# A change to a kernel

A Trainium2 kernel in Tile for eight cores. Each change is traced through the code before it is run; then its result is given, and at the end why.

## The inputs

From the reference program:

~~~python
kernel_name = 'mk_hybrid_d1_jaxref_r8_7ec2b7'
~~~

The reference program's inputs, by name, type and shape, before any split over the cores:

~~~text
L0_attn_a_x: bfloat16 [16, 512, 128]
L0_attn_a_W_qkv: bfloat16 [384, 128]
L0_attn_a_b_qkv: bfloat16 [384]
L0_attn_a_W_out: bfloat16 [128, 128]
L0_attn_a_b_out: bfloat16 [128]
L0_attn_a_W_gate: bfloat16 [128, 128]
L0_attn_a_b_gate: bfloat16 [128]
L0_attn_a_scale_gain: bfloat16 [11, 16]
L0_attn_a_W_qscale: bfloat16 [11, 8]
L0_attn_a_identity_bypass: bfloat16 [16]
L0_attn_b_A: bfloat16 [128, 128]
L0_attn_b_B: bfloat16 [128, 128]
L0_attn_b_C: bfloat16 [128, 128]
L0_attn_b_gamma: bfloat16 [128]
L0_attn_b_beta: bfloat16 [128]
L0_ffn_Wg: bfloat16 [8, 128]
L0_ffn_W1: bfloat16 [8, 128, 512]
L0_ffn_b1: bfloat16 [8, 512]
L0_ffn_W2: bfloat16 [8, 512, 128]
L0_ffn_b2: bfloat16 [8, 128]
~~~

## The kernel

This version passes the check below.

~~~python
import numpy as np
import concourse.bass as bass
import concourse.tile as tile
from concourse import mybir
from concourse.kernels.custom_comms.mesh import tile_mesh_allgather_device
F16 = mybir.dt.float16
BF = mybir.dt.bfloat16
F32 = mybir.dt.float32
AF = mybir.ActivationFunctionType
ALU = mybir.AluOpType
AX = mybir.AxisListType
PSUM = bass.MemoryType.PSUM
H, HD, NS = 16, 8, 11
D4 = [0.4829629131445341, 0.8365163037378079, 0.2241438680420134, -0.1294095225512604]
OFFS = [0] + [1 << j for j in range(9)] + [3 << j for j in range(8)]
OFFS = sorted(OFFS)
NO = len(OFFS)
L, NPH = 8, 4
SEAM_TOL = 2.0 ** -8
FORCE = 0
POOL_P = (8, 10, 12, 14, 16)
POOL_R = (3, 6, 9, 12, 15)
C = 512 // L
def input_shard_spec():
    return {"L0_attn_a_x": (("core_a", "core_b", "hbm"), None, None)}
def _coef():
    m = np.zeros((NS, H, NO, H), np.float32)
    for oi, o in enumerate(OFFS):
        for j in range(NS):
            for tau in (1, 2, 3):
                if (1 << j) * tau == o:
                    for h in range(H):
                        m[j, h, oi, h] += D4[tau]
    m = m.reshape(NS * H, NO * H)
    out = np.zeros((128, 2, NO * H), np.float32)
    out[:96, 0] = m[:96]
    out[:80, 1] = m[96:]
    return out
def _consts():
    p = np.arange(128)
    c = {}
    c["ident"] = np.eye(128)
    sel = np.zeros((128, 2, 32))
    for i in range(2):
        sel[p, i, i * 16 + p // 8] = 1
    c["sel"] = sel
    c["zsel"] = (np.arange(128)[:, None] % 16 == p[None, :] // 8) * 1.0
    z16 = (np.arange(128)[:, None] % 16 == np.arange(16)[None, :]) * 1.0
    c["zsel16"] = z16
    c["coef"] = _coef()
    c["tri"] = (p[:, None] < p[None, :]) * 1.0
    c["maskd"] = (p[:, None] // 8 == np.arange(16)[None, :]) * 1.0
    c["w8"] = np.tile(np.arange(8, 0, -1.0), (128, 4))
    c["e128"] = np.tile(np.arange(8) * 128.0, (128, 4))
    c["er0"] = (p[:, None] == 0) * np.tile(np.arange(8) * 128.0, 5)[None, :]
    c["er0b"] = np.tile(np.arange(8) * 128.0, (128, 1))
    row0 = np.zeros((128, 128))
    row0[0] = 1
    c["row0"] = row0
    rep = np.zeros((128, 96))
    rep[:16] = (np.arange(16)[:, None] == np.arange(96)[None, :] % 16)
    c["rep"] = rep
    oh = np.zeros((128, 8))
    for j in range(4):
        oh[32 * j + np.arange(8), np.arange(8)] = 1
    c["eye8"] = oh
    c["rep8"] = (np.arange(128)[:, None] == np.arange(128)[None, :] % 8) * 1.0
    offs, cols, parts = {}, 0, []
    for k, v in c.items():
        v = np.asarray(v, np.float16)
        offs[k] = (cols, v.shape[1:])
        v = v.reshape(128, -1)
        cols += v.shape[1]
        parts.append(v)
    return np.concatenate(parts, 1), offs
def kernel(tc: tile.TileContext, ins: dict, outs: list) -> None:
    nc = tc.nc
    I = {k[3:]: v[tuple(slice(None) for _ in v.shape)] for k, v in ins.items()}
    V, S, G, T = nc.vector, nc.scalar, nc.gpsimd, nc.tensor
    carr, coffs = _consts()
    p_ = np.arange(128)[:, None, None]
    cdram = nc.inline_tensor(carr, "cst16")
    bcarr = (p_ // 16 == np.arange(8)[None, :, None]) & (p_ % 16 == np.arange(128)[None, None, :] // 8)
    bcarr = bcarr.astype(np.float16).reshape(128, 1024)
    bcdram = nc.inline_tensor(bcarr, "cstbc")
    pcarr = (np.arange(128)[:, None] + 128.0 * np.arange(8)[None, :]).astype(np.float32)
    pcdram = nc.inline_tensor(pcarr, "cst32")
    from contextlib import ExitStack, nullcontext
    ctx = ExitStack()
    pool = ctx.enter_context(tc.tile_pool(name="main", bufs=1))
    ps = ctx.enter_context(tc.tile_pool(name="ps", bufs=4, space=PSUM))
    def sb(shape, dt, name, bufs=None, tag=None):
        if bufs:
            return pool.tile(shape, dt, name=name, tag=tag or name.rstrip("0123456789"), bufs=bufs)
        return pool.tile(shape, dt, name=name)
    cur = [0]
    def bank(name, shape=(128, 512), dt=F32):
        return ps.tile(list(shape), dt, name=name, tag=f"bk{cur[0]}")
    ncol = carr.shape[1]
    x0 = sb([128, 8, 128], BF, "x0")
    ct = sb([128, ncol], F16, "ct")
    wraw = sb([128, 8, 128], BF, "wraw")
    wgraw = sb([8, 128], BF, "wgraw")
    bqkv = sb([128, 4], BF, "bqkv")
    wqsT = sb([8, NS], BF, "wqsT")
    byp = sb([16, 1], BF, "byp")
    rows = sb([128, 176 + 128 + 1024], BF, "rows")
    b1 = sb([128, 512], BF, "b1")
    gb = sb([128, 2, 128], BF, "gb")
    pc32 = sb([128, 8], F32, "pc32")
    bcf = sb([128, 8, 128], F16, "bcf")
    W1 = sb([128, 8, 512], BF, "W1")
    W2 = sb([128, 8, 4, 128], BF, "W2")
    sgf = I["attn_a_scale_gain"].rearrange("s h -> (s h)").rearrange("(o n) -> o n", o=1)
    xv = I["attn_a_x"].rearrange("b (p t) d -> b p (t d)", p=128)
    V.memset(rows[:], 0.0)
    V.memset(b1[:], 0.0)
    nc.sync.dma_start(x0[:, 0:4, :].rearrange("p t d -> p (t d)"), xv[0])
    nc.scalar.dma_start(x0[:, 4:8, :].rearrange("p t d -> p (t d)"), xv[1])
    G.dma_start(ct[:, 0:128], cdram[:, 0:128])
    nc.sync.dma_start(wraw[:, 0:3, :], I["attn_a_W_qkv"].rearrange("(j p) d -> p j d", p=128))
    nc.scalar.dma_start(ct[:, 128:], cdram[:, 128:])
    G.dma_start(bqkv[:, 0:3], I["attn_a_b_qkv"].rearrange("(j p) -> p j", p=128))
    G.dma_start(wqsT[:], I["attn_a_W_qscale"].rearrange("s e -> e s"))
    nc.sync.dma_start(rows[0:1, 0:176], sgf)
    nc.sync.dma_start(byp[:], I["attn_a_identity_bypass"].rearrange("(p o) -> p o", o=1))
    nc.sync.dma_start(wraw[:, 3, :], I["attn_a_W_gate"])
    nc.scalar.dma_start(bqkv[:, 3:4], I["attn_a_b_gate"].rearrange("(p o) -> p o", o=1))
    G.dma_start(wraw[:, 4, :], I["attn_a_W_out"])
    nc.sync.dma_start(rows[0:1, 176:304], I["attn_a_b_out"].rearrange("(o n) -> o n", o=1))
    G.dma_start(wraw[:, 5, :], I["attn_b_A"])
    G.dma_start(wraw[:, 6, :], I["attn_b_B"])
    G.dma_start(wraw[:, 7, :], I["attn_b_C"])
    nc.sync.dma_start(bcf[:].rearrange("p a b -> p (a b)"), bcdram[:])
    nc.sync.dma_start(wgraw[:], I["ffn_Wg"])
    nc.sync.dma_start(pc32[:], pcdram[:])
    nc.sync.dma_start(W1[:], I["ffn_W1"].rearrange("e d h -> d e h"))
    for j in range(4):
        nc.sync.dma_start(b1[32 * j:32 * j + 8, :], I["ffn_b1"])
    nc.sync.dma_start(W2[:], I["ffn_W2"].rearrange("e (p c) d -> p e c d", p=128))
    nc.sync.dma_start(rows[0:1, 304:1328], I["ffn_b2"].rearrange("e d -> (e d)").rearrange("(o n) -> o n", o=1))
    nc.sync.dma_start(gb[:, 0, :], I["attn_b_gamma"].partition_broadcast(128))
    nc.sync.dma_start(gb[:, 1, :], I["attn_b_beta"].partition_broadcast(128))
    S.preload_act_table_set("natural_log_exp_and_others")
    def cst(k):
        o, shp = coffs[k]
        n = int(np.prod(shp))
        a = ct[:, o:o + n]
        if len(shp) == 2:
            a = a.rearrange("p (a b) -> p a b", a=shp[0])
        return a
    identb = sb([128, 128], BF, "identb")
    V.tensor_copy(identb[:], cst("ident"))
    ident = cst("ident")
    onest = sb([128, 128], F16, "onest")
    G.memset(onest[:], 1.0)
    iotat = sb([128, 1024], F16, "iotat")
    G.iota(iotat[:], pattern=[[1, 1024]], base=0, channel_multiplier=0, allow_small_or_imprecise_dtypes=True)
    WT = sb([128, 8, 128], BF, "WT")
    def wtr(lo, hi, name):
        wt_ps = ps.tile([128, 4, 128], BF, name=name, tag=f"bk{cur[0]}")
        for i in range(lo, hi):
            T.transpose(wt_ps[:, i - lo, :], wraw[:, i, :], identb[:])
        return wt_ps
    w_ = wtr(0, 3, "wt_a")
    V.tensor_copy(WT[:, 0:3, :], w_[:, 0:3, :])
    AT, CT = WT[:, 5, :], WT[:, 7, :]
    BTc = sb([128, 128], F16, "BTc")
    BT = BTc[:]
    bq32 = sb([128, 3], F32, "bq32")
    V.tensor_copy(bq32[:], bqkv[:, 0:3])
    wq_ps = bank("wq_ps", (128, NS))
    T.matmul(wq_ps[:], cst("rep8")[0:8, :], wqsT[:], start=True, stop=True)
    wqs = sb([128, NS], F32, "wqs")
    V.tensor_copy(wqs[:], wq_ps[:])
    wqblk = sb([128, NS, H], BF, "wqblk")
    V.tensor_tensor(wqblk[:], wqs[:].unsqueeze(2).to_broadcast([128, NS, H]),
                    cst("maskd").unsqueeze(1).to_broadcast([128, NS, H]), ALU.mult)
    sg32 = sb([128, 2], F32, "sg32")
    sgp = ps.tile([128, 2, 128], BF, name="sgp", tag=f"bk{cur[0]}")
    T.transpose(sgp[0:96, 0, :], rows[:, 0:96], identb[:])
    T.transpose(sgp[0:80, 1, :], rows[:, 96:176], identb[:])
    V.tensor_copy(sg32[0:96, 0:1], sgp[0:96, 0, 0:1])
    V.tensor_copy(sg32[0:80, 1:2], sgp[0:80, 1, 0:1])
    sp = sb([16, 4], F32, "sp")
    S.activation(sp[:, 0:1], byp[:], AF.Abs)
    S.activation(sp[:, 1:2], sp[:, 0:1], AF.Exp, scale=-1.0)
    S.activation(sp[:, 2:3], sp[:, 1:2], AF.Ln, bias=1.0)
    spf = sb([16, 1], F32, "spf")
    V.scalar_tensor_tensor(spf[:], byp[:], 0.0, sp[:, 2:3], ALU.max, ALU.add)
    rep32 = sb([16, 96], F32, "rep32")
    V.tensor_copy(rep32[:], cst("rep")[0:16, :])
    byp_ps = bank("byp_ps", (96, 1))
    T.matmul(byp_ps[:], rep32[:], spf[:], start=True, stop=True)
    bypc = sb([96, 1], F32, "bypc")
    V.tensor_scalar(bypc[:], byp_ps[:], float(D4[0]), None, ALU.add)
    coef = cst("coef")
    V.tensor_scalar(coef[0:96, 0, 0:16], cst("zsel16")[0:96, :], bypc[:], None, ALU.mult)
    V.tensor_scalar(coef[0:80, 1, 0:16], cst("zsel16")[0:80, :], bypc[0:80, :], None, ALU.mult)
    epst = sb([128, 1], F32, "epst")
    V.memset(epst[:], 1e-5)
    halfn = sb([128, 4], F32, "halfn")
    G.memset(halfn[:], -0.5)
    bg32 = sb([128, 1], F32, "bg32")
    slot1h = sb([128, 8, 128], F16, "slot1h")
    WgT = sb([128, 8], F16, "WgT")
    WgTb = sb([128, 8], F16, "WgTb")
    gh = sb([128, 2, 128], F16, "gh")
    flg = sb([128, 10], F32, "flg")
    thr = sb([128, 10], F32, "thr")
    V.memset(thr[:, 0:4], 128.0)
    V.memset(thr[:, 4:8], 512.0)
    V.memset(thr[:, 8:10], SEAM_TOL)
    def late_consts():
        w_ = wtr(3, 7, "wt_b")
        V.tensor_copy(WT[:, 3, :], w_[:, 0, :])
        V.tensor_scalar(WT[:, 4, :], w_[:, 1, :], 0.5, None, ALU.mult)
        V.tensor_copy(WT[:, 5:7, :], w_[:, 2:4, :])
        w_ = wtr(7, 8, "wt_c")
        V.tensor_copy(WT[:, 7, :], w_[:, 0, :])
        V.tensor_scalar(bg32[:], bqkv[:, 3:4], 0.5, None, ALU.mult)
        wg_ps = ps.tile([128, 8], BF, name="wg_ps", tag=f"bk{cur[0]}")
        T.transpose(wg_ps[:], wgraw[:], identb[0:8, 0:8])
        V.tensor_copy(WgTb[:], wg_ps[:])
        bm_ps = bank("bm_ps", (128, 128))
        T.matmul(bm_ps[:], onest[:], WT[:, 6, :], start=True, stop=True)
        V.scalar_tensor_tensor(BTc[:], bm_ps[:], -1.0 / 128, WT[:, 6, :], ALU.mult, ALU.add)
        wm_ps = bank("wm_ps", (128, 8))
        T.matmul(wm_ps[:], onest[:], WgTb[:], start=True, stop=True)
        V.scalar_tensor_tensor(WgT[:], wm_ps[:], -1.0 / 128, WgTb[:], ALU.mult, ALU.add)
        V.tensor_copy(gh[:], gb[:])
        G.tensor_copy(slot1h[:], cst("eye8").unsqueeze(2).to_broadcast([128, 8, 128]))
    def urgent(f):
        def g(*a, **k):
            with tc.high_priority():
                return f(*a, **k)
        return g
    def ln_stats(src_of_t, key, use_act, dt=F32):
        st = sb([128, 4, 6], F32, f"st{key}")
        mv = sb([128, 4, 2], F32, f"mv{key}")
        for t in range(4):
            V.bn_stats(st[:, t, :], src_of_t(t))
        for t in range(4):
            V.bn_aggr(mv[:, t, :], st[:, t, :])
        rs = sb([128, 4], dt, f"rs{key}")
        if use_act:
            S.activation(rs[:], mv[:, :, 1], AF.Ln, bias=epst[:])
            S.activation(rs[:], rs[:], AF.Exp, scale=-0.5)
        else:
            ve = sb([128, 4], F32, f"ve{key}")
            G.tensor_scalar(ve[:], mv[:, :, 1], 1e-5, None, ALU.add)
            G.tensor_tensor(rs[:], ve[:], halfn[:], ALU.pow)
        return mv, rs
    def ln(src_of_t, key, b, use_act=False, want_T=True):
        mv, rs = ln_stats(src_of_t, key, use_act)
        xn = sb([128, 4, 128], F16, f"xn{key}", bufs=2, tag=f"xn{b}")
        for t in range(4):
            V.tensor_scalar(xn[:, t, :], src_of_t(t), mv[:, t, 0:1], rs[:, t:t + 1], ALU.subtract, ALU.mult)
        if not want_T:
            return xn, None
        tp = ps.tile([128, 4, 128], F16, name=f"tp{key}", tag=f"bk{cur[0]}")
        for t in range(4):
            T.transpose(tp[:, t, :], xn[:, t, :], ident)
        xnT = sb([128, 512], F16, f"xnT{key}", bufs=2, tag=f"xnT{b}")
        S.copy(xnT[:].rearrange("d (p t) -> d t p", t=4), tp[:])
        return xn, xnT
    pall = [[sb([128, 512], F16, f"p{b}_{oi}") for oi in range(NO)] for b in range(2)]
    for b in range(2):
        for oi, o in enumerate(OFFS):
            if o:
                G.memset(pall[b][oi][:, 0:o], 0.0)
    last_exp = [None]
    def attn_front(b):
        xin = x0[:, 4 * b:4 * b + 4, :]
        xn, xnT = ln(lambda t: xin[:, t, :], f"a{b}", b, use_act=True)
        xnf = xnT[:]
        qkv = []
        for j in range(3):
            pj = bank(f"qkv{b}{j}")
            T.matmul(pj[:], WT[:, j, :], xnf, start=True, stop=True)
            s = sb([128, 512], F16, f"qkvs{b}_{j}")
            if j == 0:
                V.tensor_scalar(s[:], pj[:], bq32[:, j:j + 1], None, ALU.add)
            else:
                S.activation(s[:], pj[:], AF.Identity, bias=bq32[:, j:j + 1])
            qkv.append(s)
        q, k, v = qkv
        negm = sb([128, 4, H], BF, f"negm{b}")
        wqf = wqblk[:].rearrange("p s h -> p (s h)")
        for i in range(2):
            lt = bank(f"lt{b}{i}")
            for u in range(2):
                t = 2 * i + u
                T.matmul(lt[:, u * 256:u * 256 + 176], q[:, t::4], wqf, start=True, stop=False)
                T.matmul(lt[:, u * 256:u * 256 + 176], cst("row0"), rows[:, 0:176], start=False, stop=True)
            src = lt[:].rearrange("p (u c) -> p u c", u=2)[:, :, 0:176].rearrange("p u (s h) -> p u h s", s=NS)
            V.tensor_reduce(negm[:, 2 * i:2 * i + 2, :], src, AX.X, ALU.max, negate=True)
        negr = sb([128, 4, 6, H], BF, f"negr{b}")
        V.tensor_copy(negr[:], negm[:].unsqueeze(2).to_broadcast([128, 4, 6, H]))
        es = []
        for hf, (n, s0, ns) in enumerate(((96, 0, 6), (80, 6, 5))):
            ep = bank(f"ep{b}{hf}", (n, 512))
            T.matmul(ep[:], wqf[:, s0 * 16:(s0 + ns) * 16], q[:], start=True, stop=False)
            for t in range(4):
                T.matmul(ep[:, t::4],
                         negr[:, t, 0:ns, :].rearrange("p s h -> p (s h)"), ident,
                         start=False, stop=(t == 3))
            e = sb([n, 512], F16, f"e{b}_{hf}")
            S.activation(e[:], ep[:], AF.Exp, bias=sg32[0:n, hf:hf + 1])
            es.append(e)
        zb = bank(f"zb{b}")
        T.matmul(zb[:], cst("zsel")[0:96, :], es[0][:], start=True, stop=False)
        T.matmul(zb[:], cst("zsel")[0:80, :], es[1][:], start=False, stop=True)
        lz = sb([128, 512], F32, f"lz{b}", bufs=1)
        S.activation(lz[:], zb[:], AF.Ln)
        rz = sb([128, 512], F16, f"rz{b}")
        last_exp[0] = S.activation(rz[:], lz[:], AF.Exp, scale=-1.0)
        qp = sb([128, 512], F16, f"qp{b}")
        V.tensor_tensor(qp[:], q[:], rz[:], ALU.mult)
        av = []
        for g in range(3):
            m = min(128, NO * H - g * 128)
            ap_ = bank(f"ap{b}{g}", (m, 512))
            T.matmul(ap_[:], coef[0:96, 0, g * 128:g * 128 + m], es[0][:], start=True, stop=False)
            T.matmul(ap_[:], coef[0:80, 1, g * 128:g * 128 + m], es[1][:], start=False, stop=True)
            a = sb([m, 512], F16, f"a{b}_{g}")
            S.copy(a[:], ap_[:])
            av.append(a)
        return xin, xnf, qp, k, v, av
    def attn_bulk(b, st_, gl):
        xin, xnf, qp, k, v, av = st_
        def products(g):
            for oi in range(8 * g, min(8 * g + 8, NO)):
                o = OFFS[oi]
                eng = G if oi in POOL_P else V
                eng.tensor_tensor(pall[b][oi][:, o:], qp[:, o:], k[:, 0:512 - o], ALU.mult)
        @urgent
        def sums(g):
            idxs = list(range(8 * g, min(8 * g + 8, NO)))
            m = len(idxs) * 16
            sp_ = bank(f"S{b}{g}", (m, 512))
            for i in range(2):
                for j in range((len(idxs) + 1) // 2):
                    T.matmul(sp_[32 * j:32 * j + 32, :], cst("sel")[:, i, :], pall[b][idxs[2 * j + i]][:],
                             start=(i == 0), stop=(i == 1))
            V.tensor_tensor(av[g][:], sp_[:], av[g][:], ALU.mult)
        cur[0] = 1
        acc = bank(f"acc{b}")
        cur[0] = b
        def spread(oi):
            o, g, n_ = OFFS[oi], oi // 8, oi % 8
            m = 128 if g < 2 else 32
            wp = bank(f"w{b}{oi}")
            T.matmul(wp[:, o:], bcf[0:m, n_, :], av[g][:, o:], start=True, stop=True)
            ws = sb([128, 512], F16, f"ws{b}_{oi}", bufs=4, tag=f"ws{b}")
            S.copy(ws[:, o:], wp[:, o:])
            r = sb([128, 512], F16, f"r{b}_{oi}", bufs=4, tag=f"r{b}")
            eng = G if oi in POOL_R else V
            eng.tensor_tensor(r[:, o:], ws[:, o:], v[:, 0:512 - o], ALU.mult)
            return r
        def gather_in(oi, r):
            o = OFFS[oi]
            T.matmul(acc[:, o:], ident, r[:, o:], start=(oi == 0), stop=(oi == NO - 1))
        products(0)
        sums(0)
        products(1)
        sums(1)
        products(2)
        rs_ = {}
        for oi in range(NO + 2):
            if oi == 4:
                sums(2)
            if oi < NO:
                rs_[oi] = spread(oi)
            if oi >= 2:
                gather_in(oi - 2, rs_[oi - 2])
        if b == 0:
            late_consts()
        with tc.high_priority():
            gt = bank(f"gt{b}")
            T.matmul(gt[:], WT[:, 3, :], xnf, start=True, stop=True)
            th = sb([128, 512], F16, f"th{b}")
            with tc.issue_after(gl.ins):
                S.activation(th[:], gt[:], AF.Tanh, bias=bg32[:], scale=0.5)
            gd = sb([128, 512], F16, f"gd{b}")
            V.scalar_tensor_tensor(gd[:], th[:], 1.0, acc[:], ALU.add, ALU.mult)
            op = bank(f"op{b}")
            opv = op[:].rearrange("p (t n) -> p t n", t=4)
            for t in range(4):
                T.matmul(opv[:, t, :], gd[:, t::4], WT[:, 4, :], start=True, stop=False)
                T.matmul(opv[:, t, :], cst("row0"), rows[:, 176:304], start=False, stop=True)
            x1 = sb([128, 4, 128], F16, f"x1_{b}")
            V.tensor_tensor(x1[:], opv, xin, ALU.add)
        return x1
    @urgent
    def gate(b, x, key, fi):
        slow = fi is None
        tp = ps.tile([128, 4, 128], F16, name=f"tx{key}", tag=f"bk{b}")
        for t in range(4):
            T.transpose(tp[:, t, :], x[:, t, :], ident)
        xT = sb([128, 4, 128], F16, f"xT{key}", bufs=1, tag=f"xT{b}")
        S.copy(xT[:], tp[:])
        lg = bank(f"lg{key}", (128, 32))
        for t in range(4):
            T.matmul(lg[:, t * 8:t * 8 + 8], xT[:, t, :], WgT[:], start=True, stop=True)
        lgv = lg[:].rearrange("p (t e) -> p t e", t=4)
        mx = sb([128, 4], F32, f"mx{key}", bufs=1, tag=f"mx{b}")
        V.tensor_reduce(mx[:], lgv, AX.X, ALU.max)
        oh = sb([128, 4, 8], F16, f"oh{key}", bufs=1, tag=f"oh{b}")
        V.tensor_tensor(oh[:], lgv, mx[:].unsqueeze(2).to_broadcast([128, 4, 8]), ALU.is_equal)
        if slow:
            w8 = cst("w8").rearrange("p (t e) -> p t e", t=4)
            V.tensor_tensor(oh[:], oh[:], w8, ALU.mult)
            m2 = sb([128, 4], F16, f"m2{key}", bufs=1, tag=f"m2{b}")
            V.tensor_reduce(m2[:], oh[:], AX.X, ALU.max)
            V.tensor_tensor(oh[:], oh[:], m2[:].unsqueeze(2).to_broadcast([128, 4, 8]), ALU.is_equal)
        rk = bank(f"rk{key}", (128, 40))
        rkv = rk[:].rearrange("p (t e) -> p t e", e=8)
        if slow:
            T.matmul(rk[:, 0:32], cst("tri"), oh[:].rearrange("p t e -> p (t e)"), start=True, stop=False)
        else:
            T.matmul(rk[:], cst("row0"), cst("er0"), start=True, stop=False)
            T.matmul(rk[:, 0:32], cst("tri"), oh[:].rearrange("p t e -> p (t e)"), start=False, stop=False)
        nt = 4 if slow else 5
        for t in range(nt - 1):
            T.matmul(rkv[:, t + 1:nt, :], onest[:], oh[:, t, :].unsqueeze(1).to_broadcast([128, nt - 1 - t, 8]),
                     start=False, stop=(t == nt - 2))
        kf = sb([128, 4], F32, f"kf{key}", bufs=1, tag=f"kf{b}")
        pen = sb([128, 32], F32, f"pen{key}", bufs=1, tag=f"pen{b}")
        penv = pen[:].rearrange("p (t e) -> p t e", t=4)
        V.tensor_tensor(penv, rkv[:, 0:4, :], oh[:], ALU.mult)
        V.tensor_reduce(kf[:], penv, AX.X, ALU.add)
        if not slow:
            return kf, rkv
        es = sb([128, 4], F32, f"es{key}", bufs=1, tag=f"es{b}")
        V.tensor_tensor(penv, cst("e128").rearrange("p (t e) -> p t e", t=4), oh[:], ALU.mult)
        V.tensor_reduce(es[:], penv, AX.X, ALU.add)
        return kf, es
    def load_flags(b, rkv, key, fi):
        cn = sb([128, 8], F32, f"cn{key}", bufs=1, tag=f"cn{b}")
        V.tensor_tensor(cn[:], rkv[:, 4, :], cst("er0b"), ALU.subtract)
        V.tensor_reduce(flg[:, fi:fi + 1], cn[:], AX.X, ALU.max)
        V.tensor_reduce(flg[:, 4 + fi:5 + fi], cn[:], AX.X, ALU.add)
    @urgent
    def centred(b, x, key):
        mv, rs = ln_stats(lambda t: x[:, t, :], key, False)
        xc = sb([128, 4, 128], F16, f"xc{key}", bufs=2, tag=f"xn{b}")
        for t in range(4):
            V.tensor_scalar(xc[:, t, :], x[:, t, :], mv[:, t, 0:1], None, ALU.subtract)
        return xc, rs
    def ffn_in(b, xn, rs, kf, key, dest=None):
        kh = sb([128, 4], F16, f"kh{key}", bufs=1, tag=f"kh{b}")
        V.tensor_copy(kh[:], kf[:])
        Pm = []
        for t in range(4):
            p_ = sb([128, 1024], F16, f"Pm{key}{t}", bufs=4, tag=f"Pm{b}")
            V.tensor_scalar(p_[:], iotat[:], kf[:, t:t + 1], rs[:, t:t + 1], ALU.is_equal, ALU.mult)
            Pm.append(p_)
        xg = sb([128, 1024], F16, f"xg{key}", bufs=1, tag=f"xg{b}")
        for hf in range(2):
            gp = bank(f"gp{key}{hf}")
            for t in range(4):
                T.matmul(gp[:], xn[:, t, :], Pm[t][:, hf * 512:(hf + 1) * 512], start=(t == 0), stop=(t == 3))
            S.copy(xg[:, hf * 512:(hf + 1) * 512], gp[:])
        kr = bank(f"kr{key}")
        for t in range(4):
            T.matmul(kr[:, t * 128:(t + 1) * 128], kh[:, t:t + 1].to_broadcast([128, 128]), ident, start=True, stop=True)
        krs = sb([128, 512], F16, f"krs{key}", bufs=1, tag=f"krs{b}")
        S.copy(krs[:], kr[:])
        hT = dest[0] if dest else sb([128, 4, 1024], F16, f"hT{key}", bufs=1, tag=f"hT{b}")
        for hf in range(2):
            hps = [bank(f"hp{key}{c}{hf}") for c in range(4)]
            for c in range(4):
                T.matmul(hps[c][:], b1[32 * c:32 * c + 32, c::4], slot1h[32 * c:32 * c + 32, hf * 4:hf * 4 + 4, :],
                         start=True, stop=False)
            for c in range(4):
                hp = hps[c]
                for u in range(4):
                    e = hf * 4 + u
                    T.matmul(hp[:, u * 128:(u + 1) * 128], W1[:, e, c::4], xg[:, e * 128:(e + 1) * 128],
                             start=False, stop=(u == 3))
                S.activation(hT[:, c, hf * 512:(hf + 1) * 512], hp[:], AF.Gelu)
        PT = dest[1] if dest else sb([128, 8, 512], F16, f"PT{key}", bufs=1, tag=f"PT{b}")
        for e in range(8):
            V.tensor_scalar(PT[:, e, :], krs[:], pc32[:, e:e + 1], None, ALU.is_equal)
        return hT, PT
    def ffn_out(b, hT, PT, xres, xo, key):
        ye = sb([128, 8, 128], F16, f"ye{key}", bufs=1, tag=f"ye{b}")
        for hf in range(2):
            yp = bank(f"yp{key}{hf}")
            for u in range(4):
                e = hf * 4 + u
                o_ = yp[:, u * 128:(u + 1) * 128]
                for c in range(4):
                    T.matmul(o_, hT[:, c, e * 128:(e + 1) * 128], W2[:, e, c, :], start=(c == 0), stop=False)
                T.matmul(o_, cst("row0"), rows[:, 304 + e * 128:304 + (e + 1) * 128], start=False, stop=True)
            S.copy(ye[:, hf * 4:hf * 4 + 4, :].rearrange("p e d -> p (e d)"), yp[:])
        yo = bank(f"yo{key}")
        yov = yo[:].rearrange("p (t n) -> p t n", t=4)
        for t in range(4):
            for e in range(8):
                T.matmul(yov[:, t, :], PT[:, e, t * 128:(t + 1) * 128], ye[:, e, :], start=(e == 0), stop=(e == 7))
        with tc.high_priority():
            V.tensor_tensor(xo[:], yov, xres[:], ALU.add)
        return xo
    FI = {"f0": 0, "f1": 1, "g0": 2, "g1": 3}
    def ffn_head(b, x, key):
        fi = FI[f"{key}{b}"]
        kf, rkv = gate(b, x, f"{key}{b}", fi)
        xc, rs = centred(b, x, f"{key}{b}")
        r = ffn_in(b, xc, rs, kf, f"{key}{b}")
        with tc.high_priority() if fi == 3 else nullcontext():
            load_flags(b, rkv, f"{key}{b}", fi)
        return r
    def ffn(b, x, xo, key):
        hT, PT = ffn_head(b, x, key)
        return ffn_out(b, hT, PT, x, xo, f"{key}{b}")
    @urgent
    def rnn_out(b, hh, xnT, x2, x3, key):
        xb = sb([128, 4, 128], F16, f"xb{key}", bufs=1, tag=f"xb{b}")
        V.tensor_tensor(xb[:], x2[:], gh[:, 1:2, :].to_broadcast([128, 4, 128]), ALU.add)
        yc = bank(f"yc{key}")
        ycv = yc[:].rearrange("p (t n) -> p t n", t=4)
        for t in range(4):
            T.matmul(ycv[:, t, :], hh[:, t::4], CT, start=True, stop=False)
            T.matmul(ycv[:, t, :], xnT[:, t::4], ident, start=False, stop=True)
        mv, rs = ln_stats(lambda t: ycv[:, t, :], f"y{key}", False)
        yn = sb([128, 4, 128], F16, f"yn{key}", bufs=1, tag=f"yn{b}")
        for t in range(4):
            V.scalar_tensor_tensor(yn[:, t, :], ycv[:, t, :], mv[:, t, 0:1], gh[:, 0, :], ALU.subtract, ALU.mult)
        for t in range(4):
            last = V.scalar_tensor_tensor(x3[:, t, :], yn[:, t, :], rs[:, t:t + 1], xb[:, t, :], ALU.mult, ALU.add)
        return last
    @urgent
    def rnn(b, x2, x3):
        tp = ps.tile([128, 4, 128], F16, name=f"tr{b}", tag=f"bk{b}")
        for t in range(4):
            T.transpose(tp[:, t, :], x2[:, t, :], ident)
        xT = sb([128, 4, 128], F16, f"xTr{b}", bufs=1, tag=f"xT{b}")
        S.copy(xT[:], tp[:])
        mv, rs = ln_stats(lambda t: x2[:, t, :], f"r{b}", False, F16)
        rp = bank(f"rp{b}")
        for t in range(4):
            T.matmul(rp[:, t * 128:(t + 1) * 128], rs[:, t:t + 1].to_broadcast([128, 128]), ident, start=True, stop=True)
        xnT = sb([128, 512], F16, f"xnTr{b}", bufs=2, tag=f"xnT{b}")
        V.tensor_tensor(xnT[:].rearrange("d (p t) -> d t p", t=4), xT[:], rp[:].rearrange("d (t p) -> d t p", t=4), ALU.mult)
        prev = None
        for ph in range(NPH):
            z = bank(f"z{b}{ph}")
            T.matmul(z[:], BT, xnT[:], start=True, stop=True)
            zv = z[:].rearrange("p (c l) -> p c l", l=L)
            hh = sb([128, 512], F16, f"hh{b}{ph}", bufs=2, tag=f"hh{b}")
            hv = hh[:].rearrange("p (c l) -> p c l", l=L)
            for t in range(L):
                if t > 0:
                    T.matmul(zv[:, :, t], AT, hv[:, :, t - 1], start=False, stop=True, skip_group_check=True)
                elif ph > 0:
                    T.matmul(zv[:, 1:C, 0], AT, prev[:, 0:C - 1, L - 1], start=False, stop=True, skip_group_check=True)
                S.activation(hv[:, :, t], zv[:, :, t], AF.Tanh)
            pp, prev = prev, hv
        last = rnn_out(b, hh, xnT, x2, x3, f"r{b}")
        sd = sb([128, C - 1], F16, f"sd{b}")
        with tc.issue_after(last.ins):
            V.tensor_tensor(sd[:], prev[:, 0:C - 1, L - 1], pp[:, 0:C - 1, L - 1], ALU.subtract)
            V.tensor_reduce(flg[:, 8 + b:9 + b], sd[:], AX.X, ALU.max, apply_absolute_value=True)
    def slow_ffn(x):
        kf, es = gate(0, x, "sf", None)
        xc, rs = centred(0, x, "sf")
        rr = sb([128, 4], F32, "rr")
        v1 = sb([128, 4], F32, "v1")
        kk = sb([128, 4], F32, "kk")
        V.tensor_copy(rr[:], kf[:])
        with tc.For_i(0, 4, 1):
            V.tensor_scalar(v1[:], rr[:], 0.0, None, ALU.is_ge)
            V.tensor_scalar(kk[:], rr[:], 128.0, None, ALU.is_lt)
            V.tensor_tensor(v1[:], v1[:], kk[:], ALU.mult)
            V.tensor_tensor(kk[:], rr[:], es[:], ALU.add)
            V.tensor_scalar(kk[:], kk[:], 1.0, None, ALU.add)
            V.tensor_tensor(kk[:], kk[:], v1[:], ALU.mult)
            V.tensor_scalar(kk[:], kk[:], -1.0, None, ALU.add)
            hT, PT = ffn_in(0, xc, rs, kk, "sf")
            ffn_out(0, hT, PT, x, x, "sf")
            V.tensor_scalar(rr[:], rr[:], -128.0, None, ALU.add)
    def slow_rnn(x):
        xn, xnT = ln(lambda t: x[:, t, :], "sr", 0)
        hh = sb([128, 512], F16, "shh", bufs=2, tag="hh0")
        hv = hh[:].rearrange("p (c l) -> p c l", l=L)
        pst = sb([128, C], F16, "pst")
        V.memset(pst[:], 0.0)
        with tc.For_i(0, C, 1):
            z = bank("sz")
            T.matmul(z[:], BT, xnT[:], start=True, stop=True)
            zv = z[:].rearrange("p (c l) -> p c l", l=L)
            for t in range(L):
                h_in = pst[:] if t == 0 else hv[:, :, t - 1]
                T.matmul(zv[:, :, t], AT, h_in, start=False, stop=True, skip_group_check=True)
                S.activation(hv[:, :, t], zv[:, :, t], AF.Tanh)
            V.tensor_copy(pst[:, 1:C], hv[:, 0:C - 1, L - 1])
        rnn_out(0, hh, xnT, x, x, "sr")
    ov = outs[0][:, :, :].rearrange("(r b) (p t) d -> b p r (t d)", r=8, p=128)
    def gather(b, xo):
        every = sb([128, 8, 512], BF, f"every{b}", bufs=1, tag=f"hT{b}")
        tile_mesh_allgather_device(tc, every[:], xo[:].rearrange("p t d -> p (t d)"), "R p f -> S p R f",
                                   replica_groups=[list(range(8))])
        nc.sync.dma_start(ov[b], every[:])
    def at(b, f, *a):
        cur[0] = b
        return f(b, *a)
    fr = [at(b, attn_front) for b in range(2)]
    with tc.issue_after(last_exp[0].ins):
        gl = S.preload_act_table_set("gelu_and_others")
    x1, x2, x3 = {}, {}, {}
    for b in range(2):
        x2[b] = sb([128, 4, 128], F16, f"x2_{b}")
        x3[b] = sb([128, 4, 128], F16, f"x3_{b}")
    xob = [sb([128, 4, 128], BF, f"xo{b}") for b in range(2)]
    x1[0] = at(0, attn_bulk, fr[0], gl)
    x1[1] = at(1, attn_bulk, fr[1], gl)
    at(0, ffn, x1[0], x2[0], "f")
    at(0, rnn, x2[0], x3[0])
    at(1, ffn, x1[1], x2[1], "f")
    at(1, rnn, x2[1], x3[1])
    at(0, ffn, x3[0], xob[0], "g")
    hT1, PT1 = at(1, ffn_head, x3[1], "g")
    bad = sb([128, 10], F16, "bad")
    bad1 = sb([128, 1], F32, "bad1")
    badi = sb([128, 1], mybir.dt.int32, "badi")
    cur[0] = 0
    with tc.high_priority():
        V.tensor_tensor(bad[:], flg[:], thr[:], ALU.is_gt)
        bp = bank("badp", (128, 10))
        T.matmul(bp[:], onest[:], bad[:], start=True, stop=True)
        V.tensor_reduce(bad1[:], bp[:], AX.X, ALU.max)
        V.tensor_copy(badi[:], bad1[:])
    rv = nc.values_load(badi[0:1, 0:1], min_val=0, max_val=128)
    with tc.If(rv > FORCE):
        cur[0] = 0
        xw = sb([128, 4, 128], F16, "xw")
        xs = sb([128, 4, 128], F16, "xs")
        with tc.For_i(0, 2, 1):
            V.tensor_copy(xw[:], x1[0][:])
            with tc.For_i(0, 2, 1):
                slow_ffn(xw)
                V.tensor_copy(xs[:], xw[:])
                slow_rnn(xw)
            V.tensor_copy(xob[0][:], x3[1][:])
            V.tensor_copy(x3[1][:], xs[:])
            V.tensor_copy(x1[0][:], x1[1][:])
        V.memset(PT1[:], 0.0)
        V.memset(hT1[:], 0.0)
    cur[0] = 1
    gather(0, xob[0])
    ffn_out(1, hT1, PT1, x3[1], xob[1], "g1")
    gather(1, xob[1])
    ctx.close()
~~~

## The check

Each version is built for the chip and then run in the instruction-level simulator with its race detector on. The run must end, and the outputs must be finite and agree with the reference within bounds. A version can fail by a data race, a semaphore race, a deadlock, NaN or inf, wrong values, a read of memory that it has not written, or a refusal by the build. The simulator fills memory that was never written with NaN and refuses most reads of bytes that still belong to an earlier tile. Tile gives a tile its slot at its first write; tiles of one tag take their slots in the order in which the code first writes them, while other ready work may be reordered; a deadlock over slots is found when the kernel is built. The race detector takes semaphore waits and drains, with what follows from them, as order. Queue order serves between TensorE's matmuls and transposes, except in the row-tile case below; on another engine it does not order a compute instruction's write after an earlier compute instruction's read, whatever the distance. It also counts as data races, when nothing orders them, two engines on one PSUM bank and 32-partition quadrant, reads included; two matmuls from different row tiles of one tiling mode into one bank and quadrant; and two Pool instructions in which different Q7 cores both read or both write the same 16 partitions, the cores being counted from each operand's start partition. A wait on an engine's compute instruction covers its earlier compute instructions. Most reads of SBUF or PSUM bytes last written under another tensor's name are refused, padding included.

## Change 1, to the kernel above

~~~diff
--- before.py
+++ after.py
@@ -73,6 +73,189 @@
         cols += v.shape[1]
         parts.append(v)
     return np.concatenate(parts, 1), offs
+def _mask(a, width):
+    off = a.offset
+    dims = [tuple(d) for d in a.ap]
+    p0, np_ = off // width, dims[0][1]
+    m = 1
+    for st, n in reversed(dims[1:]):
+        if st == 0 or n == 1:
+            continue
+        span = m.bit_length()
+        if st >= span and n > 4:
+            r, k, have = m, 1, m
+            while k * 2 <= n:
+                r |= r << (st * k)
+                k *= 2
+            while k < n:
+                r |= m << (st * k)
+                k += 1
+            m = r
+        else:
+            r = 0
+            for k in range(n):
+                r |= m << (st * k)
+            m = r
+    return m << (off % width), p0, p0 + np_
+def _accesses(aps):
+    for x in aps:
+        a = getattr(x, "bass_ap", None)
+        if a is None or type(a.tensor).__name__ != "Tile":
+            continue
+        width = 1
+        for n in list(a.tensor.shape)[1:]:
+            width *= n
+        yield a.tensor.name, _mask(a, width), a
+def _free(a):
+    n = 1
+    for _, k in list(a.ap)[1:]:
+        n *= k
+    return n
+def _cost(i, psum_names):
+    kind, eng = type(i).__name__, str(i.engine).split(".")[-1]
+    outs = [x.bass_ap for x in i.outs if getattr(x, "bass_ap", None) is not None]
+    ins = [x.bass_ap for x in i.ins if getattr(x, "bass_ap", None) is not None]
+    if "DMA" in kind:
+        return {"SP": 450, "Activation": 667, "Pool": 1000}[eng]
+    n = max([_free(a) for a in outs] + [_free(a) for a in ins] + [1]) if eng != "PE" else _free(outs[0])
+    ptrs = sum(1 for a in ins[1:] if _free(a) == 1)
+    if eng == "PE":
+        return 4 + n * 0.51
+    if eng == "Activation":
+        if not outs:
+            return 1283
+        return (n + 61) / 1.2 + 93 * ptrs
+    wide = any(a.tensor.name in psum_names or str(a.dtype).endswith("float32") for a in ins + outs if _free(a) > 1)
+    if eng == "Pool":
+        if "TensorTensor" in kind:
+            return 980 if n <= 8 else 30 + 2.1 * n
+        return 150 + 0.95 * n
+    if kind in ("InstTensorScalarPtr", "InstTensorCopy", "InstMemset") and not wide and len(
+            [a for a in ins if _free(a) > 1]) < 2:
+        rate = 4
+    elif wide or "Reduce" in kind or "BN" in kind or "ScalarPtr" in kind:
+        rate = 1
+    else:
+        rate = 2
+    return 69 + n / rate / 0.96 + 60 * ptrs
+def place(tc, nc, first, slots, psum_names):
+    todo = [i for i in nc.cur_bb.bb.instructions][first:]
+    n = len(todo)
+    eng = [str(i.engine).split(".")[-1] for i in todo]
+    cost = [_cost(i, psum_names) for i in todo]
+    dma = ["DMA" in type(i).__name__ for i in todo]
+    preds = [set() for _ in todo]
+    writers, readers, users = {}, {}, {}
+    tables = [None, []]
+    for k, i in enumerate(todo):
+        for name, (m, p, q), _ in _accesses(i.ins):
+            for w, wm, wp, wq in writers.get(name, ()):
+                if name in psum_names or wm & m and wp < q and p < wq:
+                    preds[k].add(w)
+            readers.setdefault(name, []).append((k, m, p, q))
+            users.setdefault(name, set()).add(k)
+        for name, (m, p, q), _ in _accesses(i.outs):
+            for w, wm, wp, wq in writers.get(name, ()):
+                if wm & m and wp < q and p < wq:
+                    preds[k].add(w)
+            for w, wm, wp, wq in readers.get(name, ()):
+                if w != k and (name in psum_names or wm & m) and wp < q and p < wq:
+                    preds[k].add(w)
+            if eng[k] == "PE" and name in psum_names and writers.get(name):
+                preds[k].add(writers[name][-1][0])
+            writers.setdefault(name, []).append((k, m, p, q))
+            users.setdefault(name, set()).add(k)
+        if eng[k] == "Activation" and not dma[k]:
+            if not i.outs or "LoadAct" in type(i).__name__:
+                preds[k].update(tables[1])
+                tables = [k, []]
+            else:
+                if tables[0] is not None:
+                    preds[k].add(tables[0])
+                tables[1].append(k)
+    succ = [[] for _ in todo]
+    for k in range(n):
+        for p in preds[k]:
+            succ[p].append(k)
+    def lat(a, b):
+        if dma[a]:
+            return 2200
+        if eng[a] != eng[b]:
+            return 200
+        return {"PE": 0, "DVE": 127, "Activation": 190, "Pool": 100}.get(eng[a], 100)
+    tail = [0.0] * n
+    for k in reversed(range(n)):
+        tail[k] = cost[k] + max([lat(k, j) + tail[j] for j in succ[k]], default=0.0)
+    left = [len(p) for p in preds]
+    ready = [0.0] * n
+    free = {e: 0.0 for e in set(eng)}
+    order = {e: [] for e in free}
+    open_ = {e: set() for e in free}
+    for k in range(n):
+        if not left[k]:
+            open_[eng[k]].add(k)
+    names = [set(nm for nm, _, _ in _accesses(list(i.ins) + list(i.outs))) & set(slots) for i in todo]
+    users_left = {nm: len(u) for nm, u in users.items()}
+    held, ends, queue = {}, {}, {}
+    for i in todo:
+        for nm, _, _ in _accesses(list(i.ins) + list(i.outs)):
+            if nm in slots:
+                line = queue.setdefault(slots[nm][0], [])
+                if nm not in line:
+                    line.append(nm)
+    done, dma_free = 0, 0.0
+    while done < n:
+        best = None
+        for e, ks in open_.items():
+            for k in ks:
+                t = max(ready[k], free[e])
+                for nm in names[k]:
+                    tag, bufs = slots[nm]
+                    h = held.setdefault(tag, {})
+                    if nm not in h:
+                        if queue[tag][len(h)] != nm or sum(1 for v in h.values() if v is None) >= bufs:
+                            t = None
+                            break
+                        over = sorted(h.values(), key=lambda v: (v is None, v or 0.0))
+                        if len(over) >= bufs:
+                            t = max(t, over[len(over) - bufs] + 100)
+                if t is None:
+                    continue
+                c = (t, -tail[k], k)
+                if best is None or c < best:
+                    best = c
+        assert best is not None, "no instruction can be placed"
+        t, _, k = best
+        e = eng[k]
+        open_[e].discard(k)
+        order[e].append(k)
+        end = t + cost[k]
+        free[e] = end
+        if dma[k]:
+            size = sum(_free(a) * a.ap[0][1] * 2 for _, _, a in _accesses(i_ for i_ in todo[k].outs))
+            dma_free = max(dma_free, end) + size / 300.0
+            end = dma_free
+        for nm in names[k]:
+            h = held[slots[nm][0]]
+            h.setdefault(nm, None)
+            ends[nm] = max(ends.get(nm, 0.0), end)
+            users_left[nm] -= 1
+            if not users_left[nm]:
+                h[nm] = ends[nm]
+        for j in succ[k]:
+            ready[j] = max(ready[j], end + lat(k, j))
+            left[j] -= 1
+            if not left[j]:
+                open_[eng[j]].add(j)
+        done += 1
+    for e, ks in order.items():
+        if e == "SP":
+            continue
+        for a, b in zip(ks, ks[1:]):
+            tc.add_manual_dep(todo[b], todo[a].name,
+                              mybir.DependencyInfo(mybir.DependencyClass.NoSync, mybir.DependencyReason.DATA),
+                              reason="placed")
+    return max(free.values())
 def kernel(tc: tile.TileContext, ins: dict, outs: list) -> None:
     nc = tc.nc
     I = {k[3:]: v[tuple(slice(None) for _ in v.shape)] for k, v in ins.items()}
@@ -89,13 +272,20 @@
     ctx = ExitStack()
     pool = ctx.enter_context(tc.tile_pool(name="main", bufs=1))
     ps = ctx.enter_context(tc.tile_pool(name="ps", bufs=4, space=PSUM))
+    slots = {}
+    def noted(t, tag, bufs):
+        slots[t[:].tensor.name] = (tag, bufs)
+        return t
     def sb(shape, dt, name, bufs=None, tag=None):
         if bufs:
-            return pool.tile(shape, dt, name=name, tag=tag or name.rstrip("0123456789"), bufs=bufs)
+            return noted(pool.tile(shape, dt, name=name, tag=tag, bufs=bufs), tag, bufs)
         return pool.tile(shape, dt, name=name)
+    def psum(shape, dt, name, tag):
+        return noted(ps.tile(shape, dt, name=name, tag=tag), tag, 4)
     cur = [0]
     def bank(name, shape=(128, 512), dt=F32):
-        return ps.tile(list(shape), dt, name=name, tag=f"bk{cur[0]}")
+        return psum(list(shape), dt, name, f"bk{cur[0]}")
+    first = len(nc.cur_bb.bb.instructions)
     ncol = carr.shape[1]
     x0 = sb([128, 8, 128], BF, "x0")
     ct = sb([128, ncol], F16, "ct")
@@ -158,7 +348,7 @@
     G.iota(iotat[:], pattern=[[1, 1024]], base=0, channel_multiplier=0, allow_small_or_imprecise_dtypes=True)
     WT = sb([128, 8, 128], BF, "WT")
     def wtr(lo, hi, name):
-        wt_ps = ps.tile([128, 4, 128], BF, name=name, tag=f"bk{cur[0]}")
+        wt_ps = psum([128, 4, 128], BF, name, f"bk{cur[0]}")
         for i in range(lo, hi):
             T.transpose(wt_ps[:, i - lo, :], wraw[:, i, :], identb[:])
         return wt_ps
@@ -177,7 +367,7 @@
     V.tensor_tensor(wqblk[:], wqs[:].unsqueeze(2).to_broadcast([128, NS, H]),
                     cst("maskd").unsqueeze(1).to_broadcast([128, NS, H]), ALU.mult)
     sg32 = sb([128, 2], F32, "sg32")
-    sgp = ps.tile([128, 2, 128], BF, name="sgp", tag=f"bk{cur[0]}")
+    sgp = psum([128, 2, 128], BF, "sgp", f"bk{cur[0]}")
     T.transpose(sgp[0:96, 0, :], rows[:, 0:96], identb[:])
     T.transpose(sgp[0:80, 1, :], rows[:, 96:176], identb[:])
     V.tensor_copy(sg32[0:96, 0:1], sgp[0:96, 0, 0:1])
@@ -219,7 +409,7 @@
         w_ = wtr(7, 8, "wt_c")
         V.tensor_copy(WT[:, 7, :], w_[:, 0, :])
         V.tensor_scalar(bg32[:], bqkv[:, 3:4], 0.5, None, ALU.mult)
-        wg_ps = ps.tile([128, 8], BF, name="wg_ps", tag=f"bk{cur[0]}")
+        wg_ps = psum([128, 8], BF, "wg_ps", f"bk{cur[0]}")
         T.transpose(wg_ps[:], wgraw[:], identb[0:8, 0:8])
         V.tensor_copy(WgTb[:], wg_ps[:])
         bm_ps = bank("bm_ps", (128, 128))
@@ -258,7 +448,7 @@
             V.tensor_scalar(xn[:, t, :], src_of_t(t), mv[:, t, 0:1], rs[:, t:t + 1], ALU.subtract, ALU.mult)
         if not want_T:
             return xn, None
-        tp = ps.tile([128, 4, 128], F16, name=f"tp{key}", tag=f"bk{cur[0]}")
+        tp = psum([128, 4, 128], F16, f"tp{key}", f"bk{cur[0]}")
         for t in range(4):
             T.transpose(tp[:, t, :], xn[:, t, :], ident)
         xnT = sb([128, 512], F16, f"xnT{key}", bufs=2, tag=f"xnT{b}")
@@ -311,7 +501,7 @@
         zb = bank(f"zb{b}")
         T.matmul(zb[:], cst("zsel")[0:96, :], es[0][:], start=True, stop=False)
         T.matmul(zb[:], cst("zsel")[0:80, :], es[1][:], start=False, stop=True)
-        lz = sb([128, 512], F32, f"lz{b}", bufs=1)
+        lz = sb([128, 512], F32, f"lz{b}")
         S.activation(lz[:], zb[:], AF.Ln)
         rz = sb([128, 512], F16, f"rz{b}")
         last_exp[0] = S.activation(rz[:], lz[:], AF.Exp, scale=-1.0)
@@ -395,7 +585,7 @@
     @urgent
     def gate(b, x, key, fi):
         slow = fi is None
-        tp = ps.tile([128, 4, 128], F16, name=f"tx{key}", tag=f"bk{b}")
+        tp = psum([128, 4, 128], F16, f"tx{key}", f"bk{b}")
         for t in range(4):
             T.transpose(tp[:, t, :], x[:, t, :], ident)
         xT = sb([128, 4, 128], F16, f"xT{key}", bufs=1, tag=f"xT{b}")
@@ -533,7 +723,7 @@
         return last
     @urgent
     def rnn(b, x2, x3):
-        tp = ps.tile([128, 4, 128], F16, name=f"tr{b}", tag=f"bk{b}")
+        tp = psum([128, 4, 128], F16, f"tr{b}", f"bk{b}")
         for t in range(4):
             T.transpose(tp[:, t, :], x2[:, t, :], ident)
         xT = sb([128, 4, 128], F16, f"xTr{b}", bufs=1, tag=f"xT{b}")
@@ -632,11 +822,12 @@
         T.matmul(bp[:], onest[:], bad[:], start=True, stop=True)
         V.tensor_reduce(bad1[:], bp[:], AX.X, ALU.max)
         V.tensor_copy(badi[:], bad1[:])
+    psum_names = {nm for nm, (tag, _) in slots.items() if tag.startswith("bk")}
+    print("placed", place(tc, nc, first, slots, psum_names), len(nc.cur_bb.bb.instructions))
     rv = nc.values_load(badi[0:1, 0:1], min_val=0, max_val=128)
     with tc.If(rv > FORCE):
         cur[0] = 0
-        xw = sb([128, 4, 128], F16, "xw")
-        xs = sb([128, 4, 128], F16, "xs")
+        xw, xs = x2[0], x2[1]
         with tc.For_i(0, 2, 1):
             V.tensor_copy(xw[:], x1[0][:])
             with tc.For_i(0, 2, 1):
~~~

### Trace

1. Hunks in order.
 - New `_mask`, `_accesses`, `_free`, `_cost`: bitmask of the elements an operand names, and a cost per instruction.
 - New `place`: derives predecessors, list-schedules everything traced since `first`, and chains each engine except SP with NoSync edges.
 - `slots`, `noted`, `psum`: record tag and bufs per tile name. `sb` drops its `name.rstrip` fallback.
 - `wt_ps`, `sgp`, `wg_ps`, `tp` in `ln`, `gate` and `rnn` become `psum(...)`; tags `bk0`/`bk1`, 4 slots each, unchanged.
 - `lz` loses `bufs=1`.
 - `place` is called after `badi` and before `values_load`.
 - `xw, xs = x2[0], x2[1]` replaces two new tiles.

2. Does any `sb(..., bufs=...)` call now arrive with no tag? The printed calls with bufs are `xn`, `xnT`, `ws`, `r`, `xT`, `mx`, `oh`, `m2`, `kf`, `pen`, `es`, `cn`, `xc`, `kh`, `Pm`, `xg`, `krs`, `hT`, `PT`, `ye`, `xb`, `yn`, `hh`, `every`. All give `tag=`. `lz{b}` was the only one without, and its hunk moves it to the untagged path. Names stay distinct: `lz0`, `lz1`. SBUF shrinks by the two dropped tiles, so no space sum is needed.

3. `xw, xs = x2[0], x2[1]`: shapes are [128,4,128] F16 in both forms. Last ordinary readers are `rnn(b, x2[b], x3[b])` and `rnn_out`'s `xb`. After the If, `ffn_out(1, hT1, PT1, x3[1], xob[1])` does not read x2. `V.tensor_copy(xw[:], x1[0][:])` writes xw before `slow_ffn(xw)` reads it. `xs` is written by `V.tensor_copy(xs[:], xw[:])` before `x3[1]` takes it. Closed by those writers.

4. `_mask`: offset modulo row width gives the column and floor division the partition. Trial: `hv[:, :, 3]`, width 512, dims [512,128],[8,64], offset 3. m=1, span=1, st=8, n=64: doubling sets bits 0,8,...,504, shifted by 3. For n=5: k runs 1,2,4, then one extra `m << 4*st`. Correct. Zero steps are skipped, so broadcasts give the base element. Whether `bass_ap` and the `"Tile"` type name exist on the builder's objects is not shown.

5. Data edges. Read after write uses overlapping masks, or any overlap of partitions for PSUM names. Write after read does the same. PE writers of one PSUM tile are chained by `writers[name][-1][0]`. Trial on `z{b}{ph}`: matmul BT, tanh t=0, matmul t=1 waits on tanh 0 through the reader list, tanh 1 waits on matmul 1, and so on to t=7. Two engines reading one PSUM tile would escape, but each PSUM tile here has a single reader engine (`tp`: S; `lt`, `rk`, `lg`, `yc`: V; `ep`: S). That closes bank pairs of two engines inside a tile.

6. Slots. `queue` lists the tiles of each tag by first access in trace order, and a new name is accepted only if `queue[tag][len(h)] == nm` and fewer than `bufs` are unfinished. Trial `bk0`: the fifth name waits until one of the first four has `users_left` 0. For the first `hh0` names, ph 2 waits until ph 0 is used up. The placing sequence is thus one linear order that respects slots, so the per-engine chains taken from it do not conflict with slot release. `hT1`/`PT1` are used later than `place`; their tag siblings `every1` come later still.

7. Activation tables. `gl` has no tile outputs, so `preds[k].update(tables[1])` puts it behind every earlier activation, `last_exp[0]` included, and each later one takes `preds[k].add(tables[0])`. The `issue_after(last_exp[0].ins)` and `issue_after(gl.ins)` edges are therefore implied by the placing. Closed for these two.

8. There is a third such block. In `rnn`: `last = rnn_out(...)`, then `with tc.issue_after(last.ins):` around `V.tensor_tensor(sd[:], prev..., pp..., ALU.subtract)` and its `V.tensor_reduce`. That gives a NoSync edge: `sd` behind `last`, both on DVE. Does `place` know it? `preds` is filled only from `_accesses(i.ins)`, `_accesses(i.outs)`, the PE chain and the Activation tables. `sd` reads hh of phases 2 and 3 and writes its own tile; `last` writes `x3` and reads `yn`, `rs`, `xb`. No common written bytes, so neither precedes the other in `preds`.

9. So which does the list schedule pick first? Let the final tanh of phase 3 end at E. `sd` has ready time E + 200. The `yc` matmuls start at E + 200: eight at 4 + 128*0.51, about 69 each, ending near E + 755. `bn_stats` is traced after all eight, and the PSUM clause makes it wait for every overlapping write, so t=0 is ready near E + 955. Four stats at about 200 and four aggregates follow. Then two Pool ops: the add at about 154, and `ALU.pow` as a tensor_tensor with n = 4, charged 980. With 200 at each crossing, `last` starts later than E + 3500.

10. The choice key is `(t, -tail[k], k)` with t the earliest start, so a ready instruction on an idle engine goes before any later one, whatever its tail. `sd` waits past `last` only if DVE stays filled, without a gap, from E + 200 for over 3 µs with work of larger tail. `yn` adds four ops inside the Pool wait, which is not enough. The other batch's FFN offers `Pm` (four at about 456) and `PT` (eight at about 260), but these hang on gate, matmul and copy chains with gaps of several hundred ns. It would have to happen for b=0 and for b=1 alike. Placing `sd` before `last` in at least one batch is the expected result.

11. Consequence: the loop `for a, b in zip(ks, ks[1:])` adds b-behind-a edges down DVE's order, hence `sd` → ... → `last`. The traced `issue_after` edge still says `last` → `sd`. Neither can be scheduled: a cycle found when the kernel is built.

12. Remaining places. `_cost` for PE reads `outs[0]`, which a matmul or transpose has. SP is left unchained, and DMAs from Pool and Activation have entries in the cost table. Reordered instructions still get their semaphores from the builder, so no data race follows.

13. Weighing: the alias of `x2` and the masks close. The one open fault is the ignored third `issue_after` edge; it depends on the placing order, which strongly favours an early `sd`. The forecast is a dependency cycle, seen as a deadlock at build. What keeps a pass possible is a DVE kept full through both `rnn_out` tails.

Verdict before the run: it deadlocks (chance of passing: 27 in 100).

### Result

The version deadlocked.

~~~text
concourse.bass_interp.DeadlockException: Deadlock detected!
Core 0, ins I-1197, InstBNStats from kernel.py::432 deadlocked waiting for instruction I-1220, InstTensorReduce from kernel.py::755 to start in instruction I-1197
Core 0, ins I-1198, InstBNStats from kernel.py::432 deadlocked waiting for instruction I-1197, InstBNStats from kernel.py::432 to start in instruction I-1198
Core 0, ins I-1199, InstBNStats from kernel.py::432 deadlocked waiting for instruction I-1197, InstBNStats from kernel.py::432 to start in instruction I-1199
Core 0, ins I-1201, InstBNStatsAggregate from kernel.py::434 deadlocked waiting for instruction I-1197, InstBNStats from kernel.py::432 to complete in instruction I-1201
Core 0, ins I-1201, InstBNStatsAggregate from kernel.py::434 deadlocked waiting for instruction I-1200, InstBNStats from kernel.py::432 to start in instruction I-1201
Core 0, ins I-1202, InstBNStatsAggregate from kernel.py::434 deadlocked waiting for instruction I-1198
~~~

## Trying a fix

Steps 8 to 11 of the trace found this fault. I-1220 at line 755 is the `tensor_reduce` of `sd`, chained before I-1197, a `bn_stats` of `ln_stats` at line 432; `issue_after(last.ins)` demands the reverse. The list is cut. Since `place` now decides DVE's order, the repair drops that older hint.

~~~diff
--- before.py
+++ after.py
@@ -749,9 +749,8 @@
                 S.activation(hv[:, :, t], zv[:, :, t], AF.Tanh)
             pp, prev = prev, hv
-        last = rnn_out(b, hh, xnT, x2, x3, f"r{b}")
+        rnn_out(b, hh, xnT, x2, x3, f"r{b}")
         sd = sb([128, C - 1], F16, f"sd{b}")
-        with tc.issue_after(last.ins):
-            V.tensor_tensor(sd[:], prev[:, 0:C - 1, L - 1], pp[:, 0:C - 1, L - 1], ALU.subtract)
-            V.tensor_reduce(flg[:, 8 + b:9 + b], sd[:], AX.X, ALU.max, apply_absolute_value=True)
+        V.tensor_tensor(sd[:], prev[:, 0:C - 1, L - 1], pp[:, 0:C - 1, L - 1], ALU.subtract)
+        V.tensor_reduce(flg[:, 8 + b:9 + b], sd[:], AX.X, ALU.max, apply_absolute_value=True)
     def slow_ffn(x):
         kf, es = gate(0, x, "sf", None)
~~~

The dropped edge carried no data: `sd` still waits for both phases of `hh`, and `bad` still waits for `flg`. The two other `issue_after` blocks concern the table load, which `place` already orders through `tables`. No tile or count changes. The risk is another order that the builder keeps and `preds` lacks, such as a slot release or a wider overlap than `_mask` sees, which this deadlock could have hidden. A pass is the more likely outcome. Chance of passing: 68 in 100.

The patched version passed the check.

The run confirms that the cycle is gone with this one edge dropped and that the check meets no second fault; the patched version was not run on a chip. The patch cures the fault. It gives up the hint that kept `sd` behind `last`, and `place` alone decides that order. The two other `issue_after` blocks stay and do not oppose the placing.

## Why change 1 failed

The order edges of a program, those from data and from hints alike, must not close a cycle; here a placed edge and a hint on one engine oppose each other. The rule follows from the code and the message: `place` fills `preds` from tile accesses, the PE chain and the activation tables, and never reads an edge that `issue_after` already set, while its own chain over DVE is just as binding.

In the original kernel the same block had no placed chain against it.

On a chip. The build stops while the instructions are being ordered, so no program exists and nothing reaches a chip.

The trace in hindsight. The decisive steps are 8 to 11. Recounted: 4 + 128*0.51 is about 69, and `last` starts after E + 3500; these hold. Step 9 is false in "The `yc` matmuls start at E + 200: eight": `hh[:, t::4]` shares bytes with the last tanh only for t = 3, so by `_mask` two matmuls follow E + 200 and the stats are ready near E + 540, not E + 955. That is still after the reduce, which is ready near E + 430. Step 10 left open whether DVE would stay full; the result settles that at least one batch placed the reduce before the stats. The message does not say which batch.

Step 6 is false in "their tag siblings `every1`": `every1` has tag `hT1`, so it is a sibling of `hT1` only; `PT1` has its own tag. Nothing hangs on it. Step 2 is false in "SBUF shrinks by the two dropped tiles": before, `name.rstrip("0123456789")` gave `lz0` and `lz1` one shared slot, and now each has its own, which takes back the 2048 bytes per partition that `xw` and `xs` gave. Step 5 is false in asking an overlap of partitions of a PSUM read after a write: as `or` binds, any earlier write of the tile counts, which is only stricter. Step 4's open doubt about `bass_ap` and `"Tile"` is settled by the patched version, which keeps those lines and passed: without `bass_ap`, `outs[0]` in `_cost` would fail, and without tile accesses `preds` would hold no data order. Step 7 rested on a guess that the preload has no tile outputs.

To carry over. When a change adds order edges from its own list schedule, check that the scheduler reads every manual edge already in the program, here each `issue_after`, and find which instruction it would place first.
